# A change to a kernel

A Trainium2 kernel in raw Bass. Each change is traced through the code before it is run; then its result is given, and at the end why.

## The inputs

The reference program's inputs, by name, type and shape:

~~~text
x: float32 [32, 128, 256]
ctx_1024: float32 [32, 128, 256]
fside_1x16xSxS2_0: float32 [1, 16, 128, 128]
mask_BxS2_bk0: bool [32, 128]
g_xattn: float32 [1]
g_ffn: float32 [1]
L0_xattn_q_w: float32 [256, 256]
L0_xattn_q_b: float32 [256]
L0_xattn_k_w: float32 [256, 256]
L0_xattn_k_b: float32 [256]
L0_xattn_v_w: float32 [256, 256]
L0_xattn_v_b: float32 [256]
L0_xattn_o_w: float32 [256, 256]
L0_xattn_o_b: float32 [256]
L0_ffn_router_w: float32 [8, 256]
L0_ffn_expert_bias: float32 [8]
L0_ffn_w1: float32 [8, 512, 256]
L0_ffn_w3: float32 [8, 512, 256]
L0_ffn_w2: float32 [8, 256, 512]
L0_ffn_sw1: float32 [2, 512, 256]
L0_ffn_sw3: float32 [2, 512, 256]
L0_ffn_sw2: float32 [2, 256, 512]
~~~

## The kernel

This version passes the check below. Parts that the changes do not touch are left out, as marked.

~~~python
# ... lines 1 to 6 stand in the diff
F32 = mybir.dt.float32
F16 = mybir.dt.float16
BF16 = mybir.dt.bfloat16
I32 = mybir.dt.int32
U8 = mybir.dt.uint8
P = 128
B, S, D = 32, 128, 256
NH, HD = 16, 16
E, NSH, HID = 8, 2, 512
C = D // P
KC = HID // P
NPAIR = B // 2
QUAD = 4
NQ = NH // QUAD
SLOT_TILES = 72
HALF = B // 2
CHUNK = 1024
NCHUNK = 3 * (NSH + E)
PRE_CHUNKS = 0
ATT_CHUNKS = NPAIR
EPS = 1e-5
FRONT = 6
# ... lines 29 to 40 stand in the diff
        def sb(name, shape, dt):
            return es.enter_context(nc.sbuf_tensor(name, shape, dt))
        def sem(name):
            return es.enter_context(nc.semaphore(name))
        xs = sb("xs", [P, B, D], F32)
        stage = sb("stage", [P, 2, CHUNK], F32)
        ident = sb("ident", [P, P], F32)
        ident16 = sb("ident16", [P, P], F16)
        stats = sb("stats", [P, B, 6], F32)
# ... lines 50 to 86 left out
        QS = [carve([NH, 2 * S], F16, 2) for _ in range(2)]
        KS = [carve([NH, 2 * S], F16, 2) for _ in range(2)]
        prob_all = carve([4 * QUAD, S], F32, 4)
        prob = [prob_all[:, QUAD * k:QUAD * k + QUAD, :] for k in range(4)]
        prob_lo = [carve([QUAD, S], F16, 2) for _ in range(4)]
        xn = carve([2, D], F32, 4)
        xnh = carve([C, 2, S], F16, 2)
        xnl = carve([C, 2, S], F16, 2)
        cf = [carve([C, 2, S], F32, 4) for _ in range(2)]
        ch = carve([C, 2, S], F16, 2)
# ... lines 97 to 103 stand in the diff
        mclamp = carve([2, NH], F32, 4)
        mrow = carve([2, S], F16, 2)
        den = carve([2, NH], F32, 4)
        rden = carve([2, NH], F32, 4)
        on = carve([2, D], F32, 4)
        onh = carve([2 * C, S], F16, 2)
        onl = carve([2 * C, S], F16, 2)
        awh = carve([4, C, D], F16, 2)
        awl = carve([4, C, D], F16, 2)
# ... lines 113 to 120 stand in the diff
        rows = [carve([D], F32, 4) for _ in range(2)]
        xh = [carve([C, P], F16, 2) for _ in range(2)]
        xl = [carve([C, P], F16, 2) for _ in range(2)]
# ... lines 124 to 143 left out
        pb = [es.enter_context(nc.psum_tensor(f"bank{i}", [P, 512], F32)) for i in range(8)]
        psT, psQ, psK, psC = pb[0], pb[1], pb[2], pb[3]
# ... lines 146 to 154 left out
        const_rows = sem("const_rows")
        idents = sem("idents")
        stage_in = [sem("stage_in0"), sem("stage_in1")]
        stage_hi = sem("stage_hi")
        stage_lo = sem("stage_lo")
        setup_dve = sem("setup_dve")
        setup_act = sem("setup_act")
        mask_out = sem("mask_out")
        zero_out = sem("zero_out")
        zeroed = sem("zeroed")
        stats_done = sem("stats_done")
        ln_step = sem("ln_step")
# ... lines 167 to 173 left out
        xl_ready = sem("xl_ready")
# ... lines 175 to 177 left out
        k_mm = sem("k_mm")
        v_mm = sem("v_mm")
        qh_ready = sem("qh_ready")
# ... lines 181 to 190 stand in the diff
        ks_in = [sem("ks_in0"), sem("ks_in1")]
        s_mm = sem("s_mm")
        mx_ready = sem("mx_ready")
        mclamp_ready = sem("mclamp_ready")
        m_mm = sem("m_mm")
        mrow_ready = sem("mrow_ready")
        m_in = [sem("m_in0"), sem("m_in1")]
# ... lines 198 to 203 stand in the diff
        on_ready = sem("on_ready")
        ot_mm = sem("ot_mm")
        onh_ready = sem("onh_ready")
        onl_ready = sem("onl_ready")
# ... lines 208 to 211 left out
        def words_high(a):
            return a.bitcast(BF16).rearrange("p (n two) -> p n two", two=2)[:, :, 1]
        def flat(a):
            return a.rearrange("p a b -> p (a b)")
        bq_f, bth_f, btl_f = flat(bq), flat(bth), flat(btl)
# ... lines 217 to 224 left out
        def weight_parts(w):
            return (wparts[:, bass.ds(w * (2 * CHUNK), CHUNK)],
                    wparts[:, bass.ds(w * (2 * CHUNK) + CHUNK, CHUNK)])
        def lows(n):
            return (n if n <= 2 else 2 if n <= 4 else n - 2) if isinstance(n, int) else n - 2
        def act_high(act, k, slot, dst):
            act.wait_ge(stage_in[slot], k)
            nc.scalar.activation(dst, stage[:, slot, :], ACT.Copy).then_inc(stage_hi, 1)
        def pool_low(pool, n, slot, hi, lo):
            pool.wait_ge(stage_hi, n)
            nc.gpsimd.tensor_tensor(lo, stage[:, slot, :], hi, ALU.subtract).then_inc(stage_lo, 1)
# ... lines 236 to 243 left out
        def known(i):
            return isinstance(i, int)
        def before(i, n):
            return i >= n if known(i) else True
        def upto(i, n):
            return i <= n if known(i) else True
# ... lines 250 to 285 left out
        LN_GROUPS = ((0, 8), (8, B - 8))
# ... lines 287 to 308 left out
        def _(sp):
            def wait_stage_slot(n):
                sp.wait_ge(stage_hi, n - 1)
                sp.sem_inc(sp_passed, 1)
                sp.wait_ge(stage_lo, lows(n - 1))
            def load_stage(slot, src):
                sp.dma_start(stage[:, slot, :], src).then_inc(stage_in[slot], 16)
            xv = x.rearrange("b s d -> s b d")
            def load_x(q):
                sp.dma_start(xs[:, 8 * q:8 * q + 8, :], xv[:, 8 * q:8 * q + 8, :]).then_inc(x_in[q], 16)
# ... lines 319 to 322 left out
            def front_src(k):
                if k < 2:
                    return attw[k]
                return (bias_q if k < 4 else bias_t)[k % 2]
            load_x(0)
            load_stage(0, front_src(0))
            load_stage(1, front_src(1))
            load_ctx(0, 0)
# ... lines 331 to 342 stand in the diff
                    sp.dma_start(scr[p].rearrange("s (c p) t -> p s c t", p=P), parts).then_inc(sent, 16)
            def stack(i, p):
                if before(i, 2):
                    sp.wait_ge(st_mm, 8 * i - 8)
                for scr, dst, sent, arrived, order in ((q_scr, QS[p], q_out, qs_in[p], (0, 0, 1)),
                                                       (k_scr, KS[p], k_out, ks_in[p], (0, 1, 0))):
                    sp.wait_ge(sent, 16 * i + 16)
                    for j, part in enumerate(order):
                        sp.dma_start(dst[HD * j:HD * j + HD],
                                     scr[p, part].rearrange("(h d) t -> d h t", d=HD)).then_inc(arrived, 16)
                row = m_scr[bass.ds(2 * i, 2), :].rearrange("b t -> (b t)").partition_broadcast(NH)
                sp.dma_start(KS[p][ROW_MASK:ROW_MASK + 1], row.unsqueeze(0)).then_inc(ks_in[p], 16)
# ... lines 355 to 377 stand in the diff
                load_stage(w % 2, wall[w])
            for s in range(2):
                sp.wait_ge(scattered[s], 16 * B)
            xsv = xslots.rearrange("(t p) d -> t p d", p=P)
            def load_rows(t, p):
                sp.wait_ge(tr_mm, t + RE - 1)
                sp.dma_start(rows[p], xsv[bass.ds(t, 1)].rearrange("a p d -> (a p) d")).then_inc(rows_in[p], 16)
# ... lines 385 to 397 left out
        def _(pool):
            nc.gpsimd.memset(ident[:, :], 0.0).then_inc(idents, 1)
            nc.gpsimd.memset(ident16[:, :], 0.0).then_inc(idents, 1)
            pool.wait_ge(idents, 2)
            nc.gpsimd.affine_select(out=ident[:, :], in_=ident[:, :], compare_op=ALU.not_equal, fill=1.0,
                                    base=0, pattern=[[-1, P]], channel_multiplier=1).then_inc(idents, 1)
            nc.gpsimd.affine_select(out=ident16[:, :], in_=ident16[:, :], compare_op=ALU.not_equal, fill=1.0,
# ... lines 405 to 412 stand in the diff
                    pool.wait_ge(v_mm, i)
                nc.gpsimd.tensor_tensor(cl.rearrange("p c b t -> p (c b t)"), cf[p].rearrange("p c b t -> p (c b t)"),
                                        ch.rearrange("p c b t -> p (c b t)"), ALU.subtract).then_inc(cl_ready, 1)
            for k in range(FRONT + PRE_CHUNKS):
                hi, lo = front_parts(k) if k < FRONT else weight_parts(k - FRONT)
                if lo is not None:
# ... lines 419 to 449 stand in the diff
                    else:
                        zero_slots(2 * k - 1)
# ... lines 452 to 513 left out
                gather(2 * k, k + HALF - 1, 0, k)
            gather(B - 1, B - 1, 1, HALF - 1)
# ... lines 516 to 522 stand in the diff
            act.wait_ge(const_in, 16 * CONSTS)
            nc.scalar.activation(gates[:, :], graw[:, :], ACT.Tanh).then_inc(setup_act, 1)
            nc.scalar.activation(rwh[:, :, :], rw_f[:, :, :], ACT.Copy).then_inc(setup_act, 1)
            def context_high(i, p, k):
                act.wait_ge(ctx_in[p], 16 * (k + 1))
                if before(i, 1):
                    act.wait_ge(v_mm, i)
                nc.scalar.activation(ch.rearrange("p c b t -> p (c b t)"), cf[p].rearrange("p c b t -> p (c b t)"),
                                     ACT.Copy).then_inc(ch_ready, 1)
            def xn_high(i):
                act.wait_ge(xt_mm, i + 1)
                if before(i, 1):
                    act.wait_ge(q_mm, i)
                nc.scalar.activation(xnh, psT[:, :].rearrange("p (b c t) -> p c b t", b=2, c=C),
                                     ACT.Copy).then_inc(xh_ready, 1)
            def qk_high(i):
                for ps, parts, col, mm, sent, ready in ((psQ, qp, 0, q_mm, q_out, qh_ready),
                                                        (psK, kp, 2, k_mm, k_out, kh_ready)):
                    act.wait_ge(mm, i + 1)
                    if before(i, 1):
                        act.wait_ge(sent, 16 * i)
                    for m in range(C):
# ... lines 545 to 561 stand in the diff
                    act.wait_ge(o_mm, i)
                nc.scalar.activation(flat(onh), psT[:, :], ACT.Copy).then_inc(onh_ready, 1)
            def take_roots(n, at, count):
                act.wait_ge(ln_var, n)
                nc.scalar.activation(std[:, at:at + count], var_eps[:, at:at + count], ACT.Sqrt).then_inc(ln_std, 1)
            def normalise(i, group):
                act.wait_ge(ln_ready, group)
                if before(i, 1):
                    act.wait_ge(xt_mm, i)
                for b in range(2):
                    nc.scalar.activation(xn[:, b, :], xs[:, bass.ds(2 * i + b, 1), :].rearrange("p a d -> p (a d)"),
                                         ACT.Identity, bias=nmr[:, bass.ds(2 * i + b, 1)],
                                         scale=rstd[:, bass.ds(2 * i + b, 1)]).then_inc(xn_ready, 1)
            for k in range(FRONT + PRE_CHUNKS):
                hi, lo = front_parts(k) if k < FRONT else weight_parts(k - FRONT)
                if k == 0:
                    act.wait_ge(setup_dve, 3)
                act_high(act, 16 * (k // 2 + 1), k % 2, hi)
                if k == 0:
                    take_roots(1, *LN_GROUPS[0])
                    normalise(0, 1)
# ... lines 583 to 614 stand in the diff
            def split_high(r, p, sect=None):
                act.wait_ge(tr_mm, r + 1)
                if not (known(r) and r < 2):
# ... lines 618 to 621 left out
                nc.scalar.activation(flat(xh[p]), pb[7 * p][:, 0:D], ACT.Copy).then_inc(th_ready, 1)
# ... lines 623 to 648 left out
            def body(r, p, sect, prev, nxt, k):
                for u, first_unit, last in steps(r, sect):
# ... lines 651 to 660 left out
                    if first_unit and prev == "E":
                        copy_y(r - 1 - RE, 1 - p, (r - 1 - RE) // 2 if known(r) else k if p else k - 1)
            moe_loop(act, body)
        @block.tensor
        def _(pe):
# ... lines 666 to 675 stand in the diff
                        last = nc.tensor.transpose(psT[:, bass.ts(k, P)], xn[:, b, bass.ts(c, P)], ident[:, :])
                last.then_inc(xt_mm, 1)
            def project_qk(ps, j, act_h, act_l, done):
                for m in range(C):
                    for c in range(C):
                        for w, a in ((awh, act_h), (awh, act_l), (awl, act_h)):
                            last = mm(ps[:, bass.ts(m, 2 * S)], w[:, j, c, bass.ts(m, P)],
                                      a[:, c].rearrange("p b t -> p (b t)"),
# ... lines 684 to 729 stand in the diff
                if k == 0:
                    pe.wait_ge(m_in[b], 16 * i + 16)
                if before(i, 1) or n >= 2:
                    pe.wait_ge(prob_ready, 8 * i + n - 1)
                mm(bank[:, :], ident16[:, :], bth_f[:, bass.ts(k, 512)], start=True, stop=False,
                   skip_group_check=True)
                mm(bank[:, :], ident16[:, :], btl_f[:, bass.ts(k, 512)], start=False, stop=False,
                   skip_group_check=True)
                for h in range(QUAD):
                    last = mm(bank[:, bass.ts(h, S)], KS[p][0:ROW_MAX + 1, QUAD * k + h, bass.ts(b, S)],
                              QS[p][0:ROW_MAX + 1, QUAD * k + h, bass.ts(b, S)], start=False, stop=True,
                              skip_group_check=True)
                last.then_inc(st_mm, 1)
# ... lines 743 to 754 stand in the diff
                    o = psC[:, hh * (HD + 1):(hh + 1) * (HD + 1)]
                    mm(o, hi[:, bass.ts(h, S)], vh[p][:, b, hh, :], start=True, stop=False)
                    mm(o, hi[:, bass.ts(h, S)], vl[p][:, b, hh, :], start=False, stop=False)
                    last = mm(o, prob_lo[n % 4][:, h, :], vh[p][:, b, hh, :], start=False, stop=True)
# ... lines 759 to 765 stand in the diff
                last.then_inc(ot_mm, 1)
            def project_out(i):
                pe.wait_ge(onl_ready, i + 1)
                pe.wait_ge(kl_ready, min(2 * i + 6, 2 * NPAIR) if known(i) else 2 * i + 6)
                for b in range(2):
                    for c in range(C):
                        for a, w in ((onh, awh), (onl, awh), (onh, awl)):
                            last = mm(psK[:, bass.ts(b, D)], a[:, b * C + c, :], w[:, 3, c, :],
                                      start=(c == 0 and a is onh and w is awh),
                                      stop=(c == C - 1 and w is awl))
                last.then_inc(o_mm, 1)
            pe.wait_ge(idents, 4)
# ... lines 778 to 804 stand in the diff
            pe.wait_ge(x1_ready, B)
            def transpose_rows(r, p, sect, half):
                if sect == "E":
                    pe.wait_ge(rows_in[p], 16 * (half + 1))
# ... lines 809 to 814 left out
                for c in range(C):
                    last = nc.tensor.transpose(pb[7 * p][:, bass.ts(c, P)], rows[p][:, bass.ts(c, P)], ident[:, :])
# ... lines 817 to 915 left out
            down(UTOT - 1, 1, 1, shared2, False, True)
        @block.vector
# ... lines 918 to 927 stand in the diff
            V.tensor_scalar(stage[:, 0, 0:C * D], stage[:, 0, 0:C * D], HD ** -0.5, None, ALU.mult).then_inc(setup_dve, 1)
            V.tensor_scalar(qkbias[:, 0:C], qkbias[:, 0:C], HD ** -0.5, None, ALU.mult).then_inc(setup_dve, 1)
# ... lines 930 to 935 left out
            def ln_variances(at, count):
                a = slice(at, at + count)
                mu, d, m2 = mean[:, a], ln_tmp[:, 0, a], ln_tmp[:, 1, a]
                ln_link(V.tensor_tensor(mu, stats[:, a, 1], stats[:, a, 4], ALU.add),
                        V.tensor_tensor(d, stats[:, a, 1], stats[:, a, 4], ALU.subtract),
                        V.tensor_tensor(m2, stats[:, a, 2], stats[:, a, 5], ALU.add))
                ln_link(V.tensor_scalar(mu, mu, 0.5, None, ALU.mult), V.tensor_tensor(d, d, d, ALU.mult))
                ln_link(V.scalar_tensor_tensor(out=m2, in0=d, scalar=D / 4, in1=m2, op0=ALU.mult, op1=ALU.add))
                V.tensor_scalar(var_eps[:, a], m2, 1.0 / D, EPS, ALU.mult, ALU.add).then_inc(ln_var, 1)
            def ln_scales(n, at, count):
                a = slice(at, at + count)
                dve.wait_ge(ln_std, n)
                ln_link(V.reciprocal(rstd[:, a], std[:, a]))
                V.scalar_tensor_tensor(out=nmr[:, a], in0=mean[:, a], scalar=-1.0, in1=rstd[:, a],
                                       op0=ALU.mult, op1=ALU.mult).then_inc(ln_ready, 1)
            def x_stats(q):
                dve.wait_ge(x_in[q], 16)
                with dve.Fori(8 * q, 8 * q + 8) as j:
                    V.bn_stats(stats[:, bass.ds(j, 1), :].rearrange("p a s -> p (a s)"),
                               xs[:, bass.ds(j, 1), :].rearrange("p a d -> p (a d)")).then_inc(stats_done, 1)
# ... lines 956 to 966 stand in the diff
                                ALU.subtract).then_inc(xl_ready, 1)
            def qk_low(i):
                for ps, parts, col, high, ready in ((psQ, qp, 0, qh_ready, ql_ready), (psK, kp, 2, kh_ready, kl_ready)):
                    dve.wait_ge(high, 2 * i + 2)
                    for m in range(C):
# ... lines 972 to 996 stand in the diff
                V.tensor_scalar(mclamp[:, b, :], mx[:, b, :], -MAX_CLAMP, MAX_CLAMP, ALU.max, ALU.min)\
                    .then_inc(mclamp_ready, 1)
            def prob_low(i, n):
                dve.wait_ge(prob_ready, 8 * i + n + 1)
                V.tensor_tensor(flat(prob_lo[n % 4]), flat(prob[n % 4]), words_high(flat(prob[n % 4])),
                                ALU.subtract).then_inc(prob_lo_ready, 1)
            def normalise_heads(i, b):
# ... lines 1004 to 1016 left out
            def residual(i):
                dve.wait_ge(o_mm, i + 1)
                dve.wait_ge(xb_ready, 2 * i + 2)
                for b in range(2):
                    xb = xs[:, bass.ds(2 * i + b, 1), :].rearrange("p a d -> p (a d)")
                    V.scalar_tensor_tensor(out=xb, in0=psK[:, bass.ts(b, D)], scalar=gates[:, 0:1], in1=xb,
                                           op0=ALU.mult, op1=ALU.add).then_inc(x1_ready, 1)
                for b in range(2):
                    dve.wait_ge(x1_ready, 2 * i + b + 1)
                    V.bn_stats(stats[:, bass.ds(2 * i + b, 1), :].rearrange("p a s -> p (a s)"),
# ... lines 1027 to 1056 stand in the diff
            dve.wait_ge(x1_ready, B)
            def row(j):
                return xs[:, bass.ds(j, 1), :].rearrange("p a d -> p (a d)")
            def make_rows(dst, j, made):
                V.tensor_scalar(dst, row(j), mean[:, bass.ds(j, 1)], rstd[:, bass.ds(j, 1)],
                                ALU.subtract, ALU.mult).then_inc(made, 1)
# ... lines 1063 to 1203 left out
            dve.wait_ge(y_mm, UTOT)
            add_shared(B - 1, 1)
# ... lines 1206 to 1212 stand in the diff
    con = np.ascontiguousarray
    def chunked(w):
        k, n = w.shape[-2:]
# ... lines 1216 to 1220 left out
    w1, w3, w2 = (np.concatenate([a[f"L0_ffn_s{k}"], a[f"L0_ffn_{k}"]]) for k in ("w1", "w3", "w2"))
    wall = np.stack([chunked(transposed(w)) for w in (w1, w3, w2)], axis=1).reshape(NCHUNK, P, CHUNK)
    fside = a["fside_1x16xSxS2_0"][0]
# ... lines 1224 to 1237 stand in the diff
        "qkb": con(np.stack([a["L0_xattn_q_b"], a["L0_xattn_k_b"]]).reshape(2 * C, P).T),
        "vb": con(a["L0_xattn_v_b"]),
        "ob": con(a["L0_xattn_o_b"]),
# ... lines 1241 to 1250 left out
~~~

## The check

Each version is built for the chip and then run in the instruction-level simulator with its race detector on. The run must end, and the outputs must be finite and agree with the reference within bounds. A version can fail by a data race, a semaphore race, a deadlock, NaN or inf, wrong values, a read of memory that it has not written, or a refusal by the build. The simulator fills memory that was never written with NaN and refuses most reads of bytes that still belong to an earlier tile.

## Change 1, to the kernel above

~~~diff
--- before.py
+++ after.py
@@ -1,6 +1,7 @@
 from contextlib import ExitStack
 import concourse.bass as bass
 from concourse import mybir
+import numpy as np
 ALU = mybir.AluOpType
 ACT = mybir.ActivationFunctionType
 AX = mybir.AxisListType
@@ -29,12 +30,13 @@
 ZERO_DMAS = NPAIR - 4
 ZERO_ROWS = SLOT_TILES // ZERO_DMAS
 LATE_CHUNKS = NCHUNK - NPAIR
-CONSTS = 9
+CONSTS = 8
 PICK_STEP, EXP_STEP, RANK_STEP, ROUTE_STEPS = 14, 15, 43, 54
 MASK_Q, MASK_K = 60000.0, -60000.0
 MAX_CLAMP = 60000.0
 ROW_MASK, ROW_MAX = 64, 96
-def build(nc, x, ctxT, bias_q, bias_t, mask, maskT, g_att, g_ffn, attw, qkb, vb, ob,
+MASK_Q_TWICE = float(np.array([MASK_Q, MASK_Q], np.float16).view(np.float32)[0])
+def build(nc, x, ctxT, bias_q, bias_t, mask, g_att, g_ffn, attw, qkb, vb, ob,
           rw, eb, wall, out):
     es = ExitStack()
     with es:
@@ -97,7 +99,9 @@
         cl = carve([C, 2, S], F16, 2)
         qp = carve([2, C, 2 * S], F16, 2)
         kp = carve([2, C, 2 * S], F16, 2)
-        v32 = carve([2, D], F32, 4)
+        vbh = carve([D], F16, 2)
+        vbl = carve([D], F16, 2)
+        mean_of = carve([S], F16, 2)
         vh = [carve([2, NH, HD + 1], F16, 2) for _ in range(2)]
         vl = [carve([2, NH, HD + 1], F16, 2) for _ in range(2)]
         mx = carve([2, NH], F32, 4)
@@ -113,8 +117,6 @@
         qkbias = carve([4], F32, 4)
         vbr = carve([D], F32, 4)
         obr = carve([D], F32, 4)
-        nmask = carve([B], F32, 4)
-        mraw = carve([B], U8, 1)
         mrow_raw = carve([S], U8, 1)
         mrow16 = carve([S], F16, 2)
         cursor[0] = WBYTES
@@ -181,10 +183,8 @@
         ql_ready = sem("ql_ready")
         kh_ready = sem("kh_ready")
         kl_ready = sem("kl_ready")
-        v32_ready = sem("v32_ready")
         vh_ready = sem("vh_ready")
         vl_ready = sem("vl_ready")
-        vmask_ready = sem("vmask_ready")
         q_out = sem("q_out")
         k_out = sem("k_out")
         qs_in = [sem("qs_in0"), sem("qs_in1")]
@@ -198,6 +198,7 @@
         st_mm = sem("st_mm")
         prob_ready = sem("prob_ready")
         prob_lo_ready = sem("prob_lo_ready")
+        prob_lo_pool = sem("prob_lo_pool")
         pv_mm = sem("pv_mm")
         den_ready = sem("den_ready")
         rden_ready = sem("rden_ready")
@@ -331,12 +332,6 @@
             load_ctx(1, 1)
             sp.wait_ge(setup_dve, 1)
             sp.dma_start(m_scr, mrow16[0:B, :]).then_inc(mask_out, 16)
-            for k in range(2, FRONT):
-                wait_stage_slot(k)
-                load_stage(k % 2, front_src(k))
-                if k < 5:
-                    load_x(k - 1)
-            sp.wait_ge(mask_out, 16)
             def parts_out(i, p):
                 for scr, parts, ready, sent in ((q_scr, qp, ql_ready, q_out), (k_scr, kp, kl_ready, k_out)):
                     sp.wait_ge(ready, 2 * i + 2)
@@ -355,23 +350,35 @@
             def max_row(i, p, b):
                 sp.wait_ge(mrow_ready, 2 * i + b + 1)
                 sp.dma_start(QS[p][ROW_MAX:ROW_MAX + 1, :, b * S:b * S + S], mrow[0:NH, b, :]).then_inc(m_in[b], 16)
+            for k in (2, 3):
+                wait_stage_slot(k)
+                load_stage(k % 2, front_src(k))
+            parts_out(0, 0)
+            wait_stage_slot(4)
+            load_stage(0, front_src(4))
             sp.wait_ge(zeroed, 5)
             sp.wait_ge(const_rows, 2)
-            parts_out(0, 0)
+            sp.wait_ge(mask_out, 16)
             stack(0, 0)
+            wait_stage_slot(5)
+            load_stage(1, front_src(5))
+            max_row(0, 0, 0)
             def body(i, p, k):
                 if upto(i, NPAIR - 3):
                     sp.wait_ge(ch_ready, i + 1)
                     sp.wait_ge(cl_ready, i + 1)
                     load_ctx(i + 2, p)
-                max_row(i, p, 0)
                 if upto(i, NPAIR - 2):
                     parts_out(i + 1, 1 - p)
+                    stack(i + 1, 1 - p)
                 max_row(i, p, 1)
+                if not before(i, 1):
+                    for q in range(1, 4):
+                        load_x(q)
+                wait_stage_slot(FRONT + i)
+                load_stage(p, wall[bass.ds(i, 1)].rearrange("a p n -> (a p) n"))
                 if upto(i, NPAIR - 2):
-                    stack(i + 1, 1 - p)
-                wait_stage_slot(FRONT + PRE_CHUNKS + i)
-                load_stage(p, wall[bass.ds(i + PRE_CHUNKS, 1)].rearrange("a p n -> (a p) n"))
+                    max_row(i + 1, 1 - p, 0)
             pair_loop(sp, body)
             for w in range(PRE_CHUNKS + ATT_CHUNKS, NCHUNK):
                 wait_stage_slot(FRONT + w)
@@ -405,8 +412,9 @@
                                     base=0, pattern=[[-1, P]], channel_multiplier=1).then_inc(idents, 1)
             for t in KS:
                 nc.gpsimd.memset(flat(t), 1.0).then_inc(const_rows, 1)
-            for t in vl:
-                nc.gpsimd.memset(t.rearrange("p b h e -> p (b h e)"), 0.0).then_inc(const_rows, 1)
+            for t, value in zip(vh + vl, (1.0, 1.0, 0.0, 0.0)):
+                nc.gpsimd.memset(t.rearrange("p b h e -> p (b h e)"), value).then_inc(const_rows, 1)
+            nc.gpsimd.memset(mean_of, 1.0 / P).then_inc(const_rows, 1)
             def context_low(i, p):
                 pool.wait_ge(ch_ready, i + 1)
                 if before(i, 1):
@@ -419,31 +427,33 @@
                     pool_low(pool, k + 1, k % 2, hi, lo)
                 if k == 1:
                     context_low(0, 0)
-            def mask_columns(i, p):
-                if before(i, 2):
-                    pool.wait_ge(pv_mm, 8 * i - 8)
-                for b in range(2):
-                    nc.gpsimd.tensor_copy(vh[p][:, b, :, HD], nmask[:, bass.ds(2 * i + b, 1)].to_broadcast([P, NH])).then_inc(vmask_ready, 1)
+                if k == 3:
+                    context_low(1, 1)
             def add_output_bias(i):
                 pool.wait_ge(xn_ready, 2 * i + 2)
                 for b in range(2):
                     xb = xs[:, bass.ds(2 * i + b, 1), :].rearrange("p a d -> p (a d)")
                     nc.gpsimd.tensor_tensor(xb, xb, obr, ALU.add).then_inc(xb_ready, 1)
-            pool.wait_ge(setup_dve, 6)
+            pool.wait_ge(setup_dve, 5)
             zv = xslots.rearrange("(n p r) d -> n p r d", p=P, r=ZERO_ROWS)
             pool.wait_ge(zeroed, 1)
             def zero_slots(n):
                 pool.dma_start(zv[bass.ds(n, 1)].rearrange("n p r d -> (n p) r d"),
                                zeros[:, :].unsqueeze(1).to_broadcast([P, ZERO_ROWS, D])).then_inc(zero_out, 16)
-            mask_columns(0, 0)
+            def prob_low(i, b):
+                pool.wait_ge(prob_ready, 8 * i + 4 * b + 4)
+                nc.gpsimd.tensor_tensor(flat(prob_lo[3]), flat(prob[3]), words_high(flat(prob[3])),
+                                        ALU.subtract).then_inc(prob_lo_pool, 1)
+            add_output_bias(0)
             def body(i, p, k):
                 if upto(i, NPAIR - 2):
-                    context_low(i + 1, 1 - p)
-                add_output_bias(i)
-                if upto(i, NPAIR - 2):
-                    mask_columns(i + 1, 1 - p)
-                hi, lo = weight_parts(i + PRE_CHUNKS)
-                pool_low(pool, FRONT + PRE_CHUNKS + i + 1, p, hi, lo)
+                    add_output_bias(i + 1)
+                prob_low(i, 0)
+                if upto(i, NPAIR - 3):
+                    context_low(i + 2, p)
+                prob_low(i, 1)
+                hi, lo = weight_parts(i)
+                pool_low(pool, FRONT + i + 1, p, hi, lo)
                 if not known(i):
                     if p == 0:
                         zero_slots(2 * k - 2)
@@ -516,7 +526,7 @@
         @block.scalar
         def _(act):
             for dst, src in ((graw[:, 0:1], g_att.partition_broadcast(P)), (graw[:, 1:2], g_ffn.partition_broadcast(P)),
-                             (mrow_raw[0:B, :], mask), (qkbias, qkb), (mraw, maskT),
+                             (mrow_raw[0:B, :], mask), (qkbias, qkb),
                              (vbr, vb.partition_broadcast(P)), (obr, ob.partition_broadcast(P)),
                              (rw_f[:, :, :], rw.rearrange("(c p) e -> p c e", p=P)), (ebr[:, :], eb.partition_broadcast(P))):
                 act.dma_start(dst, src).then_inc(const_in, 16)
@@ -545,17 +555,17 @@
                         nc.scalar.activation(parts[:, 0, m, :], ps[:, bass.ts(m, 2 * S)], ACT.Identity,
                                              bias=qkbias[:, col + m:col + m + 1]).then_inc(ready, 1)
             def v_high(i, p):
-                act.wait_ge(v32_ready, i + 1)
+                act.wait_ge(v_mm, i + 1)
+                act.wait_ge(const_rows, 7)
                 if before(i, 2):
                     act.wait_ge(pv_mm, 8 * i - 8)
-                for b in range(2):
-                    nc.scalar.activation(vh[p][:, b, :, 0:HD], v32[:, b, :].rearrange("p (h e) -> p h e", h=NH),
-                                         ACT.Copy, scale=nmask[:, bass.ds(2 * i + b, 1)]).then_inc(vh_ready, 1)
+                nc.scalar.activation(vh[p][:, :, :, 0:HD], psQ[:, :].rearrange("p (b h e) -> p b h e", b=2, h=NH),
+                                     ACT.Copy).then_inc(vh_ready, 1)
             def max_row(i, b):
                 act.wait_ge(m_mm, 2 * i + b + 1)
                 if before(i, 1):
                     act.wait_ge(m_in[b], 16 * i)
-                nc.scalar.activation(mrow[0:NH, b, :], psC[0:NH, 384:512], ACT.Copy, scale=-1.0).then_inc(mrow_ready, 1)
+                nc.scalar.activation(mrow[0:NH, b, :], psT[0:NH, 0:S], ACT.Copy, scale=-1.0).then_inc(mrow_ready, 1)
             def out_high(i):
                 act.wait_ge(ot_mm, i + 1)
                 if before(i, 1):
@@ -583,32 +593,43 @@
                 if k == 1:
                     context_high(0, 0, 0)
                     xn_high(0)
+                    normalise(1, 1)
                     qk_high(0)
-                    normalise(1, 1)
-            v_high(0, 0)
-            take_roots(2, *LN_GROUPS[1])
-            context_high(1, 1, 0)
+                if k == 3:
+                    v_high(0, 0)
+                    context_high(1, 1, 0)
+                    xn_high(1)
+                    qk_high(1)
+            max_row(0, 0)
             def body(i, p, k):
+                def exponentials(ns):
+                    for n in ns:
+                        act.wait_ge(st_mm, 8 * i + n + 1)
+                        if before(i, 1) or n >= 4:
+                            act.wait_ge(pv_mm, 8 * i + n - 3)
+                        nc.scalar.activation(flat(prob[n % 4]), pb[6 + n % 2][:, :], ACT.Exp).then_inc(prob_ready, 1)
+                if upto(i, NPAIR - 3):
+                    normalise(i + 2, 1 if not before(i, 2) else 2)
+                exponentials((0, 1))
                 if before(i, 1):
                     out_high(i - 1)
-                max_row(i, 0)
-                if upto(i, NPAIR - 2):
-                    xn_high(i + 1)
-                if upto(i, NPAIR - 3):
-                    normalise(i + 2, 2)
-                if upto(i, NPAIR - 2):
-                    qk_high(i + 1)
+                exponentials((2, 3))
                 max_row(i, 1)
                 if upto(i, NPAIR - 2):
                     v_high(i + 1, 1 - p)
-                for n in range(8):
-                    act.wait_ge(st_mm, 8 * i + n + 1)
-                    if before(i, 1) or n >= 4:
-                        act.wait_ge(pv_mm, 8 * i + n - 3)
-                    nc.scalar.activation(flat(prob[n % 4]), pb[6 + n % 2][:, :], ACT.Exp).then_inc(prob_ready, 1)
                 if upto(i, NPAIR - 3):
                     context_high(i + 2, p, k + 1)
-                act_high(act, 16 * ((FRONT + PRE_CHUNKS) // 2 + k + 1), p, weight_parts(i + PRE_CHUNKS)[0])
+                exponentials((4, 5))
+                if upto(i, NPAIR - 3):
+                    xn_high(i + 2)
+                exponentials((6, 7))
+                if upto(i, NPAIR - 2):
+                    max_row(i + 1, 0)
+                act_high(act, 16 * (FRONT // 2 + k + 1), p, weight_parts(i)[0])
+                if upto(i, NPAIR - 3):
+                    qk_high(i + 2)
+                if not before(i, 2) and before(i, 1):
+                    take_roots(2, *LN_GROUPS[1])
             pair_loop(act, body)
             out_high(NPAIR - 1)
             act.wait_ge(x1_ready, B)
@@ -666,10 +687,10 @@
             mm = nc.tensor.matmul
             def transpose_xn(i):
                 pe.wait_ge(xn_ready, 2 * i + 2)
-                if before(i, 1):
-                    pe.wait_ge(xl_ready, i)
                 if before(i, 2):
-                    pe.wait_ge(onl_ready, i - 1)
+                    pe.wait_ge(mrow_ready, 2 * i - 2)
+                elif i == 1:
+                    pe.wait_ge(xl_ready, 1)
                 for b in range(2):
                     for c in range(C):
                         k = b * C + c
@@ -684,46 +705,50 @@
                                       start=(c == 0 and w is awh and a is act_h),
                                       stop=(c == C - 1 and w is awl))
                 last.then_inc(done, 1)
-            def project(i):
+            def project_q(i):
                 pe.wait_ge(xl_ready, i + 1)
                 if before(i, 1):
-                    pe.wait_ge(v32_ready, i)
+                    pe.wait_ge(vl_ready, i)
                 project_qk(psQ, 0, xnh, xnl, q_mm)
+            def project_k(i):
                 pe.wait_ge(cl_ready, i + 1)
                 if before(i, 3):
                     pe.wait_ge(x1_ready, 2 * i - 4)
                 project_qk(psK, 1, ch, cl, k_mm)
+            def project_v(i):
                 pe.wait_ge(ql_ready, 2 * i + 2)
                 for b in range(2):
+                    o = psQ[:, bass.ts(b, D)]
+                    mm(o, mean_of, vbh, start=True, stop=False)
+                    mm(o, mean_of, vbl, start=False, stop=False)
                     for c in range(C):
                         for a, w in ((ch, awh), (cl, awh), (ch, awl)):
-                            last = mm(psQ[:, bass.ts(b, D)], a[:, c, b, :], w[:, 2, c, :],
-                                      start=(c == 0 and a is ch and w is awh),
-                                      stop=(c == C - 1 and w is awl))
+                            last = mm(o, a[:, c, b, :], w[:, 2, c, :], start=False, stop=(c == C - 1 and w is awl))
                 last.then_inc(v_mm, 1)
-            def scores(i, p, b, half):
-                for k in range(NQ):
-                    n = 4 * b + k
-                    bank = pb[4 + n % 2]
-                    if n == 0:
-                        pe.wait_ge(qs_in[p], 48 * (half + 1))
-                        pe.wait_ge(ks_in[p], 64 * (half + 1))
-                    if before(i, 1) or n >= 2:
-                        pe.wait_ge(mx_ready, 8 * i + n - 1)
-                    mm(bank[:, :], ident16[:, :], bq_f[:, bass.ts(k, 512)], start=True, stop=False,
+            def scores(i, p, b, k, half):
+                n = 4 * b + k
+                bank = pb[4 + n % 2]
+                if n == 0:
+                    pe.wait_ge(qs_in[p], 48 * (half + 1))
+                    pe.wait_ge(ks_in[p], 64 * (half + 1))
+                if before(i, 1) or n >= 2:
+                    pe.wait_ge(mx_ready, 8 * i + n - 1)
+                mm(bank[:, :], ident16[:, :], bq_f[:, bass.ts(k, 512)], start=True, stop=False,
                    skip_group_check=True)
-                    for h in range(QUAD):
-                        last = mm(bank[:, bass.ts(h, S)], QS[p][0:ROW_MAX, QUAD * k + h, bass.ts(b, S)],
-                                  KS[p][0:ROW_MAX, QUAD * k + h, bass.ts(b, S)], start=False, stop=True,
-                                  skip_group_check=True)
-                    last.then_inc(s_mm, 1)
+                for h in range(QUAD):
+                    last = mm(bank[:, bass.ts(h, S)], QS[p][0:ROW_MAX, QUAD * k + h, bass.ts(b, S)],
+                              KS[p][0:ROW_MAX, QUAD * k + h, bass.ts(b, S)], start=False, stop=True,
+                              skip_group_check=True)
+                last.then_inc(s_mm, 1)
             def transpose_max(i, b):
                 pe.wait_ge(mclamp_ready, 2 * i + b + 1)
-                if b == 0 and before(i, 1):
-                    pe.wait_ge(on_ready, 2 * i)
+                if b == 0:
+                    pe.wait_ge(xl_ready, min(i + 2, NPAIR) if known(i) else i + 2)
+                elif before(i, 1):
+                    pe.wait_ge(onl_ready, i)
                 if before(i, 1) or b:
                     pe.wait_ge(mrow_ready, 2 * i + b)
-                nc.tensor.transpose(psC[0:NH, 384:512], mclamp[:, b, :], ident[:, :]).then_inc(m_mm, 1)
+                nc.tensor.transpose(psT[0:NH, 0:S], mclamp[:, b, :], ident[:, :]).then_inc(m_mm, 1)
             def scores_t(i, p, n):
                 b, k = n // 4, n % 4
                 bank = pb[6 + n % 2]
@@ -743,12 +768,13 @@
             def values(i, p, n):
                 b, k = n // 4, n % 4
                 if n == 0:
-                    pe.wait_ge(vl_ready, 2 * i + 2)
-                    pe.wait_ge(vmask_ready, 2 * i + 2)
-                    pe.wait_ge(mrow_ready, 2 * i + 2)
+                    pe.wait_ge(vl_ready, i + 1)
                 if k == 0 and (before(i, 1) or b):
                     pe.wait_ge(on_ready, 2 * i + b)
-                pe.wait_ge(prob_lo_ready, 8 * i + n + 1)
+                if k == 3:
+                    pe.wait_ge(prob_lo_pool, 2 * i + b + 1)
+                else:
+                    pe.wait_ge(prob_lo_ready, 6 * i + 3 * b + k + 1)
                 hi = words_high(flat(prob[n % 4]))
                 for h in range(QUAD):
                     hh = QUAD * k + h
@@ -759,7 +785,7 @@
                 last.then_inc(pv_mm, 1)
             def transpose_out(i):
                 pe.wait_ge(on_ready, 2 * i + 2)
-                pe.wait_ge(xl_ready, min(i + 2, NPAIR) if known(i) else i + 2)
+                pe.wait_ge(mrow_ready, min(2 * i + 3, 2 * NPAIR) if known(i) else 2 * i + 3)
                 for k in range(2 * C):
                     last = nc.tensor.transpose(psT[:, bass.ts(k, P)], on.rearrange("p b d -> p (b d)")[:, bass.ts(k, P)],
                                                ident[:, :])
@@ -778,27 +804,64 @@
             transpose_xn(0)
             pe.wait_ge(stage_hi, 2)
             pe.wait_ge(stage_lo, 2)
-            project(0)
+            project_q(0)
+            project_k(0)
+            pe.wait_ge(setup_dve, 7)
+            pe.wait_ge(const_rows, 7)
+            project_v(0)
+            transpose_xn(1)
+            project_q(1)
+            project_k(1)
+            pe.wait_ge(stage_hi, 4)
+            for k in range(NQ):
+                scores(0, 0, 0, k, 0)
+            transpose_max(0, 0)
             pe.wait_ge(stage_hi, FRONT)
             pe.wait_ge(stage_lo, lows(FRONT))
             def body(i, p, k):
-                scores(i, p, 0, k)
+                scores(i, p, 1, 0, k)
+                scores(i, p, 1, 1, k)
+                scores_t(i, p, 0)
                 if before(i, 1):
                     transpose_out(i - 1)
-                scores(i, p, 1, k)
-                transpose_max(i, 0)
-                if upto(i, NPAIR - 2):
-                    transpose_xn(i + 1)
-                    project(i + 1)
+                scores(i, p, 1, 2, k)
+                scores_t(i, p, 1)
+                values(i, p, 0)
+                scores(i, p, 1, 3, k)
+                scores_t(i, p, 2)
+                values(i, p, 1)
+                scores_t(i, p, 3)
+                values(i, p, 2)
                 transpose_max(i, 1)
                 if before(i, 1):
                     project_out(i - 1)
-                for n in range(8):
-                    scores_t(i, p, n)
-                    if n >= 2:
-                        values(i, p, n - 2)
+                values(i, p, 3)
+                if upto(i, NPAIR - 2):
+                    project_v(i + 1)
+                if upto(i, NPAIR - 3):
+                    transpose_xn(i + 2)
+                more = upto(i, NPAIR - 2)
+                def next_scores(quad):
+                    if more:
+                        scores(i + 1, 1 - p, 0, quad, k + p)
+                next_scores(0)
+                next_scores(1)
+                scores_t(i, p, 4)
+                next_scores(2)
+                scores_t(i, p, 5)
+                values(i, p, 4)
+                next_scores(3)
+                scores_t(i, p, 6)
+                values(i, p, 5)
+                scores_t(i, p, 7)
                 values(i, p, 6)
+                if more:
+                    transpose_max(i + 1, 0)
+                if upto(i, NPAIR - 3):
+                    project_q(i + 2)
                 values(i, p, 7)
+                if upto(i, NPAIR - 3):
+                    project_k(i + 2)
             pair_loop(pe, body)
             transpose_out(NPAIR - 1)
             project_out(NPAIR - 1)
@@ -918,10 +981,11 @@
         def _(dve):
             V = nc.vector
             V.memset(zeros[:, :], 0.0).then_inc(zeroed, 1)
-            for p in range(2):
+            def clear_stack(p):
                 V.memset(flat(QS[p]).bitcast(F32), 0.0).then_inc(zeroed, 1)
                 dve.wait_ge(zeroed, 2 * p + 2)
-                V.memset(flat(QS[p])[ROW_MASK:ROW_MASK + 1, :], MASK_Q).then_inc(zeroed, 1)
+                V.memset(flat(QS[p])[ROW_MASK:ROW_MASK + 1, :].bitcast(F32), MASK_Q_TWICE).then_inc(zeroed, 1)
+            clear_stack(0)
             dve.wait_ge(const_in, 16 * CONSTS)
             V.tensor_scalar(mrow16[0:B, :], mrow_raw[0:B, :], MASK_K, None, ALU.mult).then_inc(setup_dve, 1)
             dve.wait_ge(stage_in[0], 16)
@@ -956,11 +1020,14 @@
             x_stats(0)
             dve.wait_ge(stats_done, 8)
             ln_variances(*LN_GROUPS[0])
-            V.tensor_scalar(nmask, mraw, -1.0, 1.0, ALU.mult, ALU.add).then_inc(setup_dve, 1)
             dve.wait_ge(setup_act, 2)
             V.tensor_scalar(obr, obr, gates[:, 0:1], None, ALU.mult).then_inc(setup_dve, 1)
             V.tensor_tensor(rwl[:, :, :], rw_f[:, :, :], rwh[:, :, :], ALU.subtract).then_inc(setup_dve, 1)
             ln_scales(1, *LN_GROUPS[0])
+            V.tensor_copy(vbh, vbr).then_inc(setup_dve, 1)
+            dve.wait_ge(setup_dve, 6)
+            V.tensor_tensor(vbl, vbr, vbh, ALU.subtract).then_inc(setup_dve, 1)
+            clear_stack(1)
             def xn_low(i):
                 dve.wait_ge(xh_ready, i + 1)
                 V.tensor_tensor(xnl, psT[:, :].rearrange("p (b c t) -> p c b t", b=2, c=C), xnh,
@@ -972,25 +1039,16 @@
                         V.scalar_tensor_tensor(out=parts[:, 1, m, :], in0=ps[:, bass.ts(m, 2 * S)],
                                                scalar=qkbias[:, col + m:col + m + 1], in1=parts[:, 0, m, :],
                                                op0=ALU.add, op1=ALU.subtract).then_inc(ready, 1)
-            def v_parts(i, p):
-                dve.wait_ge(v_mm, i + 1)
-                if before(i, 1):
-                    dve.wait_ge(vh_ready, 2 * i)
-                    dve.wait_ge(vl_ready, 2 * i)
-                V.tensor_tensor(v32, psQ[:, :].rearrange("p (b d) -> p b d", b=2),
-                                vbr.unsqueeze(1).to_broadcast([P, 2, D]), ALU.add).then_inc(v32_ready, 1)
-                dve.wait_ge(v32_ready, i + 1)
-                for b in range(2):
-                    dve.wait_ge(vh_ready, 2 * i + b + 1)
-                    V.scalar_tensor_tensor(out=vl[p][:, b, :, 0:HD], in0=v32[:, b, :].rearrange("p (h e) -> p h e", h=NH),
-                                           scalar=nmask[:, bass.ds(2 * i + b, 1)], in1=vh[p][:, b, :, 0:HD],
-                                           op0=ALU.mult, op1=ALU.subtract).then_inc(vl_ready, 1)
-            def maxima(i, b):
-                for k in range(NQ):
-                    n = 4 * b + k
-                    dve.wait_ge(s_mm, 8 * i + n + 1)
-                    V.tensor_reduce(mx[:, b, bass.ts(k, QUAD)], pb[4 + n % 2][:, :].rearrange("p (h t) -> p h t", h=QUAD),
-                                    AX.X, ALU.max).then_inc(mx_ready, 1)
+            def v_low(i, p):
+                dve.wait_ge(vh_ready, i + 1)
+                V.tensor_tensor(vl[p][:, :, :, 0:HD], psQ[:, :].rearrange("p (b h e) -> p b h e", b=2, h=NH),
+                                vh[p][:, :, :, 0:HD], ALU.subtract).then_inc(vl_ready, 1)
+            def maxima(i, b, k):
+                n = 4 * b + k
+                dve.wait_ge(s_mm, 8 * i + n + 1)
+                V.tensor_reduce(mx[:, b, bass.ts(k, QUAD)], pb[4 + n % 2][:, :].rearrange("p (h t) -> p h t", h=QUAD),
+                                AX.X, ALU.max).then_inc(mx_ready, 1)
+            def clamp(i, b):
                 dve.wait_ge(mx_ready, 8 * i + 4 * b + 4)
                 if before(i, 1):
                     dve.wait_ge(m_mm, 2 * i + b - 1)
@@ -1027,30 +1085,52 @@
                                xs[:, bass.ds(2 * i + b, 1), :].rearrange("p a d -> p (a d)")).then_inc(stats_done, 1)
             xn_low(0)
             qk_low(0)
-            v_parts(0, 0)
-            for q in range(1, 4):
-                x_stats(q)
-            dve.wait_ge(stats_done, B)
-            ln_variances(*LN_GROUPS[1])
-            ln_scales(2, *LN_GROUPS[1])
+            v_low(0, 0)
+            xn_low(1)
+            qk_low(1)
+            for k in range(NQ):
+                maxima(0, 0, k)
+            clamp(0, 0)
             def body(i, p, k):
-                maxima(i, 0)
+                maxima(i, 1, 0)
+                maxima(i, 1, 1)
+                prob_low(i, 0)
+                maxima(i, 1, 2)
+                prob_low(i, 1)
+                maxima(i, 1, 3)
+                clamp(i, 1)
                 if before(i, 1):
                     out_low(i - 1)
-                maxima(i, 1)
-                if upto(i, NPAIR - 2):
-                    xn_low(i + 1)
-                    qk_low(i + 1)
-                    v_parts(i + 1, 1 - p)
+                prob_low(i, 2)
                 if before(i, 1):
                     residual(i - 1)
-                for n in range(4):
-                    prob_low(i, n)
+                normalise_heads(i, 0)
+                more = upto(i, NPAIR - 2)
+                if more:
+                    v_low(i + 1, 1 - p)
+                    maxima(i + 1, 0, 0)
+                    maxima(i + 1, 0, 1)
                 prob_low(i, 4)
-                normalise_heads(i, 0)
-                for n in range(5, 8):
-                    prob_low(i, n)
+                if more:
+                    maxima(i + 1, 0, 2)
+                if upto(i, NPAIR - 3):
+                    xn_low(i + 2)
+                prob_low(i, 5)
+                if more:
+                    maxima(i + 1, 0, 3)
+                    clamp(i + 1, 0)
+                prob_low(i, 6)
                 normalise_heads(i, 1)
+                if upto(i, NPAIR - 3):
+                    qk_low(i + 2)
+                if not before(i, 1):
+                    x_stats(1)
+                elif not before(i, 2):
+                    for q in (2, 3):
+                        x_stats(q)
+                    dve.wait_ge(stats_done, B)
+                    ln_variances(*LN_GROUPS[1])
+                    ln_scales(2, *LN_GROUPS[1])
             pair_loop(dve, body)
             out_low(NPAIR - 1)
             residual(NPAIR - 1)
@@ -1206,7 +1286,6 @@
             dve.wait_ge(y_added, B)
             combine(B - 1, B - 1, 1, HALF - 1)
 def kernel(**inputs):
-    import numpy as np
     import concourse.bacc as bacc
     from concourse.bass_utils import run_bass_kernel_spmd
     a = {k: np.asarray(v) for k, v in inputs.items()}
@@ -1224,14 +1303,12 @@
     def by_row(w):
         w = w.transpose(1, 0, 2).reshape(S, 2, CHUNK)
         return con(w.transpose(1, 0, 2))
-    mask = a["mask_BxS2_bk0"]
     arrays = {
         "x": con(a["x"]),
         "ctxT": con(a["ctx_1024"].reshape(B * S, D).T),
         "bias_q": by_row(fside),
         "bias_t": by_row(transposed(fside)),
-        "mask": con(mask),
-        "maskT": con(mask.T),
+        "mask": con(a["mask_BxS2_bk0"]),
         "g_att": con(a["g_xattn"]),
         "g_ffn": con(a["g_ffn"]),
         "attw": con(np.stack([np.concatenate(aw[0:2], axis=1), np.concatenate(aw[2:4], axis=1)])),
~~~

### Trace

1. Hunks in order.
- Header: `numpy` import, `CONSTS` 9 to 8, `MASK_Q_TWICE`, `maskT` dropped.
- Buffers: `v32`, `nmask`, `mraw` go; `vbh`, `vbl`, `mean_of` come.
- Semaphores: `v32_ready`, `vmask_ready` go; `prob_lo_pool` comes.
- SP: new prelude; `load_x(1..3)` moves into pair 0; `stack` and `max_row` shift.
- Pool: memsets of `vh`, `vl`, `mean_of` (`const_rows` to 7); `prob_low` for quads 3 and 7; bias adds one pair early.
- ACT: eight constant loads; `v_high` reads psQ; max row moves from psC to psT; body interleaved, `take_roots(2)` at the end of pair 1.
- PE: `project` split in three, v bias by matmul, psT waits redone, body interleaved.
- DVE: `clear_stack`, bias split, `v_low`, `maxima`/`clamp` split, `x_stats(1)` into pair 0, `x_stats(2)`, `x_stats(3)` and the second LN group into pair 1.
- Host: `maskT` gone.

2. Space and constants. 2048+128+32 bytes go, 512+512+256 come, so the carve shrinks. Nine DMAs minus `mraw` give 8 = `CONSTS`. `MASK_Q_TWICE` packs two fp16 60000 values into a finite fp32 pattern, and the memset target is bitcast to F32. `setup_dve` runs: mrow16 1, stage 2, qkbias 3, obr 4, rwl 5, vbh 6, vbl 7. Pool's 5, DVE's 6 and PE's 7 match. `zeroed`: 1, then 2 and 3, then 4 and 5; `wait_ge(zeroed, 2 * p + 2)` gives 2 and 4. Closed.

3. V path. Who writes column HD of `vh`? The memset to 1.0, before `act.wait_ge(const_rows, 7)` (2+4+1 increments). `mean_of` is 1/128 and sums 128 equal copies of vb, giving vb. Masked keys still get the product of the mask rows, about -3.6e9, in `scores_t`, whose operands reach row 96, so exp gives 0. In `project_v` each half of psQ opens with `start=True` and finishes before the next opens; the Trainium skill's PSUM page says such a start clears the bank's bits but not its data, so the finished half survives. `project_q(i)` waits `vl_ready` i, which follows `vh_ready`, so both readers of psQ have ended. Closed.

4. Prelude deadlock? SP loads fronts 2 and 3 after `stage_hi` 1 and 2, then `parts_out(0,0)` waits `ql_ready` 2. ACT reaches `v_high(0,0)` at k=3, for which front 3 is already queued. PE's `project_v(0)` needs `ql_ready` 2. DVE's `v_low(0,0)` needs `vh_ready` 1. `qk_high(1)` needs `q_out` 16, sent by then. SP's slot 4 needs `stage_hi` 3 and slot 5 needs 4, both before `qk_high(1)` or available at k=3. `scores(0,...)` needs `stack(0,0)`; `max_row(0,0)` on ACT follows. No cycle.

5. Which pairs are unrolled? `zero_slots(2 * k - 2)` and `2 * k - 1` must cover 0..11 (`ZERO_DMAS` 12), so k is 1..6 and the symbolic pairs are 2..13. Pairs 0, 1, 14 and 15 are known integers, which the `not before(i, ...)` branches require.

6. psT. `transpose_max(i,0)` waits `xl_ready` i+2: the xn transpose of i+1 has been read. `transpose_out(i-1)` waits `mrow_ready` 2i+1, that is max row (i,0). `transpose_max(i,1)` waits `onl_ready` i. `transpose_xn(i+2)` waits `mrow_ready` 2i+2. At the end, `transpose_out(15)` waits min(33,32)=32. The chain closes.

7. psK. `project_k(2)` in pair 0 has no x1 wait; PE's preceding `project_q(2)` waits `xl_ready` 3, from `xn_low(2)`, behind `qk_low(1)` on DVE. `project_k(3)` waits `x1_ready` 2, the residual of pair 0. `project_out(i)` waits `kl_ready` 2i+6, the parts of pair i+2. Closed.

8. Probabilities. DVE makes n = 0,1,2,4,5,6: `6 * i + 3 * b + k + 1` gives 1,2,3 and 4,5,6 in pair 0, 13..18 in pair 2. Pool makes n=3 and 7: `2 * i + b + 1`. Slot reuse: exp n waits `pv_mm` 8i+n-3, so `prob_lo[n % 4]` is free. Closed.

9. Stacks. `stack(i+1)` in body i waits `st_mm` 8i, so pair i-1 has finished with that slot. The next row-max DMA follows that stack. `half` = k+p is k for i=2k and k+1 for i=2k+1, matching the 48- and 64-step waits. Scratch slot p is rewritten by `parts_out(i+2)` after `ql_ready` 2i+6, behind DVE's maxima of pair i, which needed the stack's arrival. Closed.

10. LN statistics. Who increments `stats_done`? `x_stats` does, 8 per call. `residual` does too: its `V.bn_stats(stats[:, bass.ds(2 * i + b, 1), :]...` ends in `.then_inc(stats_done, 1)`, twice per pair. Counts on DVE: `x_stats(0)` reaches 8. Body 0: `before(0,1)` is false, no residual; `x_stats(1)` reaches 16. Body 1: `residual(0)` comes first, 18. Then `for q in (2, 3): x_stats(q)` adds 16, to 34.

11. The next line is `dve.wait_ge(stats_done, B)`, B = 32. Value 32 arrives with the bn_stats of batch 29. Batches 30 and 31 are increments 33 and 34. `ln_variances(*LN_GROUPS[1])` then reads `stats[:, 8:32, 1]` and column 4, which includes batches 30 and 31. Does anything else cover them? No wait lies between, and the first reading instruction has none of its own. Before the change all four `x_stats` ran before the loop, with no residual, so 32 meant all.

12. Does DVE program order cover it? The Trainium skill's Vector engine page says the drain between Vector operations does not make a same-engine read-after-write safe, and that AWS's compiler treats one as needing a semaphore. The kernel itself chains dependent DVE steps through `ln_link` and waits. The question stays open: a read-after-write race on `stats` in SBUF.

13. Remaining places. `take_roots(2)` at the end of ACT's pair 1 waits `ln_var` 2, and `normalise(4, 2)` in pair 2 waits `ln_ready` 2, so no cycle. Batches 8 and up are not biased before that normalise, by `pool.wait_ge(xn_ready, 2 * i + 2)`. `load_x(1..3)` is issued in pair 0 ahead of its readers.

14. Weighing. Counts, banks and slots otherwise close. The one fault holds on every schedule, since the increments are in fixed DVE order: the threshold 32 is met two bn_stats too soon. Forecast: the race detector reports an unordered read of `stats` in pair 1, before any output is compared.

Verdict before the run: it fails with a data race (chance of passing: 7 in 100).

### Result

The version failed with a data race.

~~~text
RaceCondition: Single-core race (core 0)
READ(stats) without proper synchronization with prior op WRITE(stats) which is DVE instruction #129, but this READ is only synchronized with DVE instructions through #128.
Prior Instruction I-7631 : DVE BNStats out=[dt.float32@stats_set:R[DVE_tmp_7642][[192, 128], [1, 6]]] in=[dt.float32@xs_set:R[DVE_tmp_7636][[8192, 128], [1, 256]]]  update:S[stats_done]++1
Current Instruction I-7647 : DVE TensorTensor wait:S[stats_done]>=32 out=[dt.float32@mean_set+8:[[32, 128], [1, 24]]] in=[dt.float32@stats_set+49:[[192, 128], [6, 24]], dt.float32@stats_set+52:[[192, 128], [6, 24]]] op=AluOpType.add  update:S[ln_step]++1
~~~

## Trying a fix

Steps 10 to 12 found it. The READ(stats) I-7647, the first add in `ln_variances` (offset 49 = 8*6+1), waits for `stats_done` 32. The unsynchronised WRITE, DVE #129, is batch 31's BNStats, increment 34; the message grants order through #128 only. The wait must count `residual(0)`'s two.

~~~diff
--- before.py
+++ after.py
@@ -1129,5 +1129,5 @@
                     for q in (2, 3):
                         x_stats(q)
-                    dve.wait_ge(stats_done, B)
+                    dve.wait_ge(stats_done, B + 2)
                     ln_variances(*LN_GROUPS[1])
                     ln_scales(2, *LN_GROUPS[1])
~~~

By then DVE has issued 8 + 8 + 2 + 16 = 34 increments, so the wait for 34 is reachable and covers batches 30 and 31. `residual(1)` only comes in pair 2, after it, and no total changes, so later thresholds keep their meaning. No buffer or bank moves. The risk is a second fault that this race hid: the check stopped in pair 1, so later pairs, the symbolic loop and the output values are still untested. Chance of passing: 86 in 100.

The patched version passed the check.

The pass confirms that a wait for `B + 2`, reachable at 34, closes the race, and the check found no second fault behind it; the patched version was not run on a chip. It cures the fault and gives up no part of the change. One correction: "batch 31's BNStats, increment 34" misreads #129. The wait for 32 covers #128, batch 29's, so #129 is batch 30's, increment 33.

## Why change 1 failed

The rule stands in the Trainium skill's Vector engine page, which measured a Vector result read stale by the next Vector instruction when no semaphore lies between. Before the change all four `x_stats` ran ahead of the loop and of any residual, so 32 meant all batches. A chip is exposed to stale statistics for the last batch; not run.

The trace in hindsight. The forecast was right, and by the real cause. Steps 10 and 11 decided it, and step 12 supplied the rule that queue order does not cover the read. The result settles the question step 12 left open, and the pass of the patched version bears out the count of 34.

Step 5 rested on left-out lines of `pair_loop`.

To carry over. When a block that increments a semaphore moves past another incrementer of the same semaphore, recount every threshold: here `residual` adds two to `stats_done` before `wait_ge(stats_done, B)`.
